# A change to a kernel

A Trainium2 kernel in raw Bass. Each change is traced through the code before it is run; then its result is given, and at the end why.

## The inputs

From the reference program:

~~~python
kernel_name = 'mk_flamingo_gated_d4_seqx_r4_de1ee5'
~~~

The reference program's inputs, by name, type and shape:

~~~text
x: float32 [8, 256, 256]
ctx_1024: float32 [8, 256, 256]
mask_Bx1xSxS2_ik1: int32 [8, 1, 256, 256]
g_xattn: float32 [4]
g_ffn: float32 [4]
L0_ffn_routing_token: float32 [256]
L0_ffn_light_gamma: float32 [256]
L0_ffn_light_w1: float32 [256, 128]
L0_ffn_light_b1: float32 [128]
L0_ffn_light_w2: float32 [128, 256]
L0_ffn_light_b2: float32 [256]
L0_ffn_heavy_gamma: float32 [256]
L0_ffn_heavy_w1: float32 [256, 1024]
L0_ffn_heavy_b1: float32 [1024]
L0_ffn_heavy_w2: float32 [1024, 256]
L0_ffn_heavy_b2: float32 [256]
L1_xattn_Wq: float32 [256, 256]
L1_xattn_bq: float32 [256]
L1_xattn_Wk: float32 [256, 256]
L1_xattn_bk: float32 [256]
L1_xattn_Wv: float32 [256, 256]
L1_xattn_bv: float32 [256]
L1_xattn_Wo: float32 [256, 256]
L1_xattn_bo: float32 [256]
L1_ffn_Wr: float32 [256, 8]
L1_ffn_W1: float32 [8, 256, 1024]
L1_ffn_b1: float32 [8, 1024]
L1_ffn_W2: float32 [8, 1024, 256]
L1_ffn_b2: float32 [8, 256]
L2_xattn_W_q: float32 [256, 256]
L2_xattn_W_k: float32 [256, 256]
L2_xattn_W_v: float32 [256, 256]
L2_xattn_W_o: float32 [256, 256]
L2_xattn_b_o: float32 [256]
L2_ffn_norm_weight: float32 [256]
L2_ffn_gate_w: float32 [8, 256]
L2_ffn_w1: float32 [8, 512, 256]
L2_ffn_b1: float32 [8, 512]
L2_ffn_w2: float32 [8, 256, 512]
L2_ffn_b2: float32 [8, 256]
L3_xattn_Wq: float32 [256, 256]
L3_xattn_bq: float32 [256]
L3_xattn_Wkv: float32 [256, 512]
L3_xattn_bkv: float32 [512]
L3_xattn_Wo: float32 [256, 256]
L3_xattn_bo: float32 [256]
L3_ffn_w1: float32 [1024, 256]
L3_ffn_conv_w: float32 [1024, 1, 3]
L3_ffn_conv_b: float32 [1024]
L3_ffn_w2: float32 [256, 1024]
~~~

## The kernel

This version passes the check below. Parts that the changes do not touch are left out, as marked.

~~~python
from contextlib import ExitStack
import numpy as np
import concourse.bass as bass
from concourse import mybir
F32 = mybir.dt.float32
F32R = mybir.dt.float32r
BF16 = mybir.dt.bfloat16
I32 = mybir.dt.int32
U32 = mybir.dt.uint32
ALU = mybir.AluOpType
ACT = mybir.ActivationFunctionType
AX = mybir.AxisListType
ds = bass.ds
P = 128
B, S, D = 8, 256, 256
HEADS, DH = 16, 16
T = B * S
TILES = T // P
KC = D // P
GROUPS = T // 512
PAIRS = HEADS // 2
STEPS = B * PAIRS
QUADS = STEPS // 2
LAYERS = 4
EXPERTS = 8
SCALE = 1.0 / DH ** 0.5
LN_EPS = 1e-5
RMS_EPS = 1e-6
STACK = 3 * DH + 1
MAXROW = 3 * DH
SLOTS = 4
KEY, TIMES_V, BACK = 3, 4, 5
LAG = 4 * KEY + 1
PROJ_IN = {1: 32, 2: 64, 3: 96}
MASKED = -2.0 ** 100
MAGIC = 1.5 * 2.0 ** 23
NJ = {0: 9, 1: 8, 2: 4}
NT = 2 * T // P + EXPERTS - 1
RING = 4096
BIAS = D + 8 * P
W0 = KC * 9 * P + 9 * D
FED = {0: T // P, 1: 2 * T // P, 2: 2 * T // P, 3: T // P}
AHEAD = 8
LATE = (AHEAD, AHEAD + 5, T // P + AHEAD, 2 * T // P + 2, NT)
PLACES = {1: 3, 2: 5}
CUTS = 4
SPLITS = CUTS * EXPERTS
ROUTE = 17
PLANNED = 59
BY_GROUP = (0, 4, 6)
HALVES = (3, 5)
HALF = {3: 7, 5: 9}
OUT = {0: B, 1: B, 2: B, 3: B}
Q3P = 12
V_STEPS = (0, 6, 13, 17)
MASK_STEPS = (2, 4, 8, 11, 15, 19)
W0_STEPS = (15, 16, 17, 18, 19, 20, 21)
W0_CUTS = 2
LIGHT = 9
TURNS = {5: 2, 7: 3}
# ... lines 61 to 74 left out
def build(nc, io, upto=8):
    ctx = ExitStack()
    with ctx:
        def sb(name, shape, dt=F32, stack=ctx):
            return stack.enter_context(nc.sbuf_tensor(name, shape, dt))
        def sem(name, n=None):
            if n is None:
                return ctx.enter_context(nc.semaphore(name))
            return [ctx.enter_context(nc.semaphore(f"{name}{i}")) for i in range(n)]
# ... lines 84 to 89 left out
        wproj = sb("wproj", [P, 4, KC, D])
        ident = sb("ident", [P, P])
# ... lines 92 to 98 left out
        sml = sb("sml", [P, 12, TILES])
        s1 = sb("s1", [P, TILES])
        bob = sb("bob", [P, D])
        wg = sb("wg", [P, KC, EXPERTS])
        gt = sb("gt", [P, 16, TILES])
        eq = sb("eq", [P, 2, TILES, 8])
        picked = sb("picked", [P, TILES, 8], BF16)
        ones_b = sb("ones_b", [P, P], BF16)
        tri_b = sb("tri_b", [P, P], BF16)
        scan = sb("scan", [P, 2, TILES, 8])
        escan = sb("escan", [P, 4, 8])
        posf = sb("posf", [P, 2, TILES])
        tile_e = sb("tile_e", [P, 3, NT])
        table = sb("table", [1, 3, NT], I32)
        upto_e = sb("upto_e", [1, 8], I32)
        gone = sb("gone", [P, 2])
        iotas = sb("iotas", [P, P])
        tri = sb("tri", [P, P])
        zero = sb("zero", [P, 1])
        pad_row = sb("pad_row", [P, NT])
        q3 = sb("q3", [P, 8])
        ws = ExitStack()
        wslot = sb("wslot", [P, 2, 4096], F32, ws)
        wslots = wslot[:].rearrange("p s n -> p (s n)")
        def col(name, i=0, parts=P):
            return cols[0:parts, COLS[name][0] + i:COLS[name][0] + i + 1]
        at = ExitStack()
        stack = sb("stack", [P, SLOTS, 2, PAIRS, S], F32R, at)
        k_parts = stack[:, SLOTS - 1].rearrange("p q c n -> p (q c n)").rearrange("p (r h c n) -> p r h c n", r=2, h=2, c=KC)
        q_parts = sb("q_parts", [P, 2, 2, KC, 512], F32R, at)
        vpad = sb("vpad", [P, TILES, HEADS * (DH + 1) + 16], F32, at)
        mt = sb("mt", [8, 4, P], F32R, at)
        probs = sb("probs", [P, 4, 512], F32, at)
        pvs = sb("pvs", [P, 2, 256], F32, at)
        rc = sb("rc", [P, 2, 2, 4], F32, at)
        def k_hi(g):
            return k_parts[:, g % 2, 0]
        def k_lo(g):
            return k_parts[:, g % 2, 1]
        def q_lo(g):
            return q_parts[:, g % 2, 0]
        def q_hi(g):
            return q_parts[:, g % 2, 1]
        def v_heads(t, n):
            return vpad[:, t:t + n, 0:HEADS * (DH + 1)].rearrange("p t (h d) -> p t h d", d=DH + 1)
        oTs = probs
        at.close()
        ft = ExitStack()
        f0 = ExitStack()
        w0p = sb("w0p", [P, 2, 2, W0 // 2], F32R, f0)
        x0h = sb("x0h", [P, KC, T], F32R, f0)
        x0l = sb("x0l", [P, KC, T], F32R, f0)
# ... lines 151 to 155 left out
        f0.close()
        f3 = ExitStack()
# ... lines 158 to 165 left out
        f3.close()
        ws.close()
        fs = ExitStack()
        weights = sb("weights", [P, 3, 2, RING], F32R, fs)
        xn2 = sb("xn2", [P, 2, 4, D], F32, fs)
        rs = ExitStack()
        lgT = sb("lgT", [8, 512], F32, rs)
        rs.close()
# ... lines 174 to 186 left out
        fs.close()
# ... lines 188 to 213 left out
        def share(l):
            return 2 * KC * NJ[l] * P
# ... lines 216 to 223 left out
        def bias_row(l):
            return D + NJ[l] * P
# ... lines 226 to 228 left out
        yg = wslots.rearrange("p (r d) -> p r d", d=D)
        stage_i = wproj[:].rearrange("p w c n -> p (w c n)").bitcast(I32).rearrange("p (b m n) -> p b m n", b=2, m=2)
        mask_b = wslots[:, 4096:8192].bitcast(BF16).rearrange("p (b m n) -> p b m n", b=B, m=2)
        v_in = wslots[:, 0:4096].rearrange("p (t d) -> p t d", d=D)
# ... lines 233 to 242 left out
        parts = nc.dram_tensor("qk_parts", (2, 2, 2 * DH, PAIRS, T), F32, kind="Internal").ap()
        PS = ctx.enter_context(nc.psum_tensor("PS", [P, 8, 512], F32))
# ... lines 245 to 255 left out
        qhi_done, qlo_done, v_done = sem("qhi_done"), sem("qlo_done"), sem("v_done")
        k_out, q_out = sem("k_out", 2), sem("q_out", 2)
        stack_in = sem("stack_in", SLOTS)
        mt_done, row_in = sem("mt_done"), sem("row_in", 4)
        nat_mm, max_done = sem("nat_mm"), sem("max_done")
        maxT_mm = sem("maxT_mm")
        sc_mm, exp_done = sem("sc_mm"), sem("exp_done")
# ... lines 263 to 269 left out
        w0_in, w0b_in, w_in, wg_in = sem("w0_in"), sem("w0b_in"), sem("w_in", 2), sem("wg_in")
# ... lines 271 to 323 left out
        def _(sp):
            def load_ctx(g):
                sp.dma_start(ctx_at(g), io["ctxT"][:, g * 512:(g + 1) * 512].rearrange("(c p) t -> p c t", p=P)
                             ).then_inc(ctx_in[g], 16)
            for g in range(GROUPS):
                sp.dma_start(x_res[:, 4 * g:4 * g + 4, :],
                             io["x"][g * 512:(g + 1) * 512, :].rearrange("(t p) d -> p t d", p=P)).then_inc(x_in[g], 16)
                if g == 0:
                    sp.dma_start(ident[:], io["ident"]).then_inc(const_in, 16)
                    sp.dma_start(cols[:], io["cols"]).then_inc(const_in, 16)
                load_ctx(g)
            def store_k(l, g):
                sp.wait_ge(khi_done, GROUPS * l + g + 1)
                sp.wait_ge(klo_done, GROUPS * l + g + 1)
                for r, part in enumerate((k_hi(g), k_lo(g))):
                    sp.dma_start(rows_of(1, r, g), part.bitcast(F32)).then_inc(k_out[g % 2], 16)
            def store_q(l, g):
                sp.wait_ge(qhi_done, GROUPS * l + g + 1)
                sp.wait_ge(qlo_done, GROUPS * l + g + 1)
                for r, part in enumerate((q_hi(g), q_lo(g))):
                    sp.dma_start(rows_of(0, r, g), part.bitcast(F32)).then_inc(q_out[g % 2], 16)
            def load_ternary():
                sp.wait_ge(y_done[2], 16)
                sp.dma_start(wslot[:, 0, 0:2048].rearrange("p (c h) -> p c h", c=KC),
                             io["W1_3"].rearrange("(c p) h -> p c h", p=P)).then_inc(w0_in, 16)
                sp.dma_start(wslot[:, 1, 0:2048].rearrange("p (j d) -> p j d", d=D),
                             io["W2_3"].rearrange("(j p) d -> p j d", p=P)).then_inc(w0_in, 16)
            def load_proj(l):
                sp.wait_ge(xo_done[l - 1], B)
                sp.dma_start(wproj[:], io[f"wproj_{l}"].rearrange("w (c p) n -> p w c n", p=P)
                             ).then_inc(wproj_in, 16)
                sp.dma_start(bob[:], io[f"bo_{l}"]).then_inc(wproj_in, 16)
            for l in lo_l:
                if l in (1, 2):
                    if l == 2:
                        sp.wait_ge(lg_mm, GROUPS + 1)
                    sp.dma_start(wg[:], io[f"wg_{l}"].rearrange("(c p) e -> p c e", p=P)).then_inc(wg_in, 16)
                if l == 0:
                    def load_mask(b):
                        for m, name in enumerate(("mask", "maskT")):
                            sp.dma_start(stage_i[:, b % 2, m].rearrange("p (a n) -> p a n", a=2),
                                         io[name][b * S:(b + 1) * S, :].rearrange("(a p) n -> p a n", p=P)
                                         ).then_inc(mask_in[b % 2], 16)
                    for b in range(2):
                        load_mask(b)
                if l == 0:
                    def load_v(g):
                        sp.dma_start(v_in[:, 4 * g:4 * g + 4, :],
                                     io["ctx"][g * 512:(g + 1) * 512, :].rearrange("(t p) d -> p t d", p=P)).then_inc(x_in[g], 16)
                    for g in range(GROUPS):
                        if g == 2:
                            load_v(0)
                            sp.wait_ge(mask_done, 1)
                            load_mask(2)
                        store_k(0, g)
                        store_q(0, g)
                    sp.wait_ge(mask_done, 2)
                    load_mask(3)
                    for g in range(1, GROUPS):
                        load_v(g)
                elif l == 1:
                    for g in range(GROUPS):
                        store_k(l, g)
                    for g in range(GROUPS):
                        store_q(l, g)
                else:
                    for g in range(GROUPS):
                        store_k(l, g)
                    if l == 3:
                        load_ternary()
                    for g in range(GROUPS):
                        store_q(l, g)
                if l == 0:
                    for b in range(4, B):
                        sp.wait_ge(mask_done, b - 1)
                        load_mask(b)
                if l == 0:
                    w1 = wslots[:, 0:KC * NJ[0] * P].rearrange("p (c h) -> p c h", c=KC)
                    w2 = wslots[:, KC * NJ[0] * P:W0].rearrange("p (j d) -> p j d", d=D)
                    for k, n in enumerate(W0_STEPS):
                        if k == 0:
                            sp.wait_ge(v_done, GROUPS - 1)
                        if k == 4:
                            sp.wait_ge(v_done, GROUPS)
                        sp.wait_ge(sc_mm, 4 * (n - KEY))
                        if k < 4:
                            h = slice(k % 2 * W0 // 8, (k % 2 + 1) * W0 // 8)
                            sp.dma_start(w1[:, k // 2, h], io["W1_0"][k // 2 * P:(k // 2 + 1) * P, h]).then_inc(w0_in, 16)
                        else:
                            j = 3 * (k - 4)
                            sp.dma_start(w2[:, j:j + 3, :],
                                         io["W2_0"][j * P:(j + 3) * P, :].rearrange("(j p) d -> p j d", p=P)).then_inc(w0b_in, 16)
                if not ffn(l):
                    continue
                if l == 0:
                    sp.wait_ge(xo_done[0], B)
                    sp.dma_start(b2b[:], io["b2_0"]).then_inc(later_in, 16)
                    for g in range(GROUPS):
                        load_ctx(g)
                    load_proj(1)
                    sp.dma_start(xt[0:P], io["ctx"][0:P, :]).then_inc(later_in, 16)
                    sp.dma_start(tri[:], io["tri"]).then_inc(later_in, 16)
                    sp.dma_start(iotas[:], io["iotas"]).then_inc(later_in, 16)
                if l in (1, 2):
                    sp.wait_ge(xo_done[l], B)
                    for g in range(GROUPS):
                        sp.wait_ge(xn_ready, GROUPS * (2 * l + 1) + g + 1)
                        sp.dma_start(xt[P + g * 512:P + (g + 1) * 512, :].rearrange("(t p) d -> p t d", p=P), xn_slot(2 * l + 1, g)
                                     ).then_inc(xt_out, 16)
                    n0 = NT * (l - 1)
                    def load_tile(i, p):
                        sp.wait_ge(xg_mm, n0 + i - AHEAD + 1 if i < AHEAD + 2 else n0 + i - 1)
                        sp.dma_start(xg[:, p], home(i)).then_inc(xg_in[p], 16)
                    for i in range(AHEAD, NT):
                        if i in LATE:
                            n = LATE.index(i)
                            sp.wait_ge(*landed(l, n))
                        load_tile(i, i % 2)
# ... lines 442 to 453 left out
            if upto == 8:
                for g in range(GROUPS):
                    sp.wait_ge(y_done[3], 4 * (g + 1))
                    sp.dma_start(io["out"].rearrange("(t p) d -> p t d", p=P)[:, 4 * g:4 * g + 4, :],
                                 x_res[:, 4 * g:4 * g + 4, :]).then_inc(out_done, 16)
                sp.wait_ge(out_done, 16 * GROUPS)
            else:
# ... lines 461 to 464 left out
                sp.dma_start(io["out"].rearrange("(t p) d -> p t d", p=P), x_res[:]).then_inc(out_done, 16)
                sp.wait_ge(out_done, 16)
        @block.gpsimd
        def _(pool):
# ... lines 469 to 473 left out
            def load_expert(l, e):
                slot, h = e % 2, NJ[l] * P
                nc.gpsimd.dma_start(w_raw(l, e)[:, 0:KC * h].rearrange("p (c h) -> p c h", c=KC),
                                    io[f"W1_{l}"][e * D:(e + 1) * D, :].rearrange("(c p) h -> p c h", p=P)
                                    ).then_inc(w_in[slot], 16)
                nc.gpsimd.dma_start(w_raw(l, e)[:, KC * h:2 * KC * h].rearrange("p (j d) -> p j d", d=D),
                                    io[f"W2_{l}"][e * h:(e + 1) * h, :].rearrange("(j p) d -> p j d", p=P)
                                    ).then_inc(w_in[slot], 16)
            def load_stack(l, b, at):
                of, h = (1, 0)[at // 2], at % 2
                if at == 0 and b >= SLOTS:
                    pool.wait_ge(sc_mm, 2 * STEPS * l + 2 * PAIRS * (b - SLOTS + 1))
                if at == 0 and b == SLOTS - 1:
                    for g in range(GROUPS):
                        pool.wait_ge(*stored(k_out, l, g))
                if at == 0 and b < SLOTS:
                    nc.gpsimd.dma_start(stack[MAXROW:MAXROW + 65:64, b % SLOTS, 1].rearrange("p c n -> p (c n)"),
                                        io["ones_rows"]).then_inc(stack_in[b % SLOTS], 16)
                pool.wait_ge(*stored((q_out, k_out)[of], l, b // 2))
                rows = lambda r, n: stack[64 * h + DH * r:64 * h + DH * (r + n), b % SLOTS, of]
                part = parts[of, h][:, :, b * S:(b + 1) * S]
                first, both = (0, 1) if of else (2, 0)
                nc.gpsimd.dma_start(rows(first, 1), part[0:DH]).then_inc(stack_in[b % SLOTS], 16)
                nc.gpsimd.dma_start(rows(both, 2), part).then_inc(stack_in[b % SLOTS], 16)
            def scale_bo(l):
                pool.wait_ge(wproj_in, PROJ_IN[l])
                pool.wait_ge(gates, 1)
                nc.gpsimd.tensor_scalar(bob[:], bob[:], tg[:, l:l + 1], None, ALU.mult).then_inc(bias_scaled, 1)
            def add_bo(l, b):
                if b == 0:
                    pool.wait_ge(bias_scaled, 2 + l)
                    pool.wait_ge(xn_ready, GROUPS * (2 * l + 1))
                x = x_res[:, 2 * b:2 * b + 2, :]
                nc.gpsimd.tensor_tensor(x, x, bob[:].unsqueeze(1).broadcast_to([P, 2, D]), ALU.add).then_inc(bias_added, 1)
            def scale_w1(c):
                if c == 0:
                    pool.wait_ge(w0_in, 64)
                w1 = wslots[:, 0:KC * NJ[0] * P].rearrange("p (c h) -> p c h", c=KC)
                nc.gpsimd.tensor_scalar(w1[:, c, 0:P], w1[:, c, 0:P], col("gamma_l", c), None, ALU.mult).then_inc(w0_scaled, 1)
                nc.gpsimd.tensor_scalar(w1[:, c, P:], w1[:, c, P:], col("gamma_h", c), None, ALU.mult).then_inc(w0_scaled, 1)
            def lows(half, q):
                n = W0 // 2 // W0_CUTS
                at = slice(q * n, (q + 1) * n)
                pool.wait_ge(w0h_done, W0_CUTS * half + q + 1)
                pool.wait_ge(sc_mm, 2 * PAIRS * (6 + half))
                nc.gpsimd.tensor_tensor(w0p[:, half, 1, at], wslots[:, half * W0 // 2 + q * n:half * W0 // 2 + (q + 1) * n],
                                        w0p[:, half, 0, at].bitcast(F32), ALU.subtract).then_inc(w0l_done, 1)
            def put_rows(l, n):
                j, c, b = QUADS * l + n, 2 * n % PAIRS, 2 * n // PAIRS
                pool.wait_ge(mt_done, j + 1)
                nc.gpsimd.dma_start(stack[MAXROW:MAXROW + 65:64, b % SLOTS, 0, c:c + 2, :].rearrange("p c n -> p (c n)"),
                                    mt[:, j % 4, :]).then_inc(row_in[j % 4], 16)
            for l in lo_l:
                if l:
                    pool.wait_ge(*fed(l - 1))
                    pad_v()
                if l in (1, 2) and ffn(l):
                    if l == 1:
                        pool.wait_ge(y_mm[0], GROUPS * NJ[0])
                        pool.wait_ge(sc_mm, 2 * STEPS)
                    else:
                        pool.wait_ge(y_done[1], FED[1])
                    for e in range(2):
                        load_expert(l, e)
                if l == 0:
                    def make_mask(b):
                        pool.wait_ge(mask_in[b % 2], 32 * (b // 2 + 1))
                        nc.gpsimd.tensor_scalar(mask_b[:, b], stage_i[:, b % 2], 0.0, MASKED, ALU.is_equal, ALU.mult
                                                ).then_inc(mask_done, 1)
                    def take_v(g):
                        pool.wait_ge(x_in[g], 32)
                        nc.gpsimd.tensor_copy(v_heads(4 * g, 4)[:, :, :, 0:DH],
                                              v_in[:, 4 * g:4 * g + 4, :].rearrange("p t (h d) -> p t h d", d=DH)
                                              ).then_inc(v_done, 1)
                    make_mask(0)
                    for at in range(4):
                        load_stack(0, 0, at)
                    make_mask(1)
                else:
                    for at in range(4):
                        load_stack(l, 0, at)
                for at in range(3):
                    load_stack(l, 1, at)
                for n in range(QUADS):
                    put_rows(l, n)
                    if l and n == 3:
                        scale_bo(l)
                    if l and 4 <= n < 4 + B:
                        add_bo(l, n - 4)
                    if (n + 7) // 4 < B:
                        load_stack(l, (n + 7) // 4, (n + 3) % 4)
                    if l == 0 and n in V_STEPS:
                        take_v(V_STEPS.index(n))
                    if l == 0 and n in MASK_STEPS:
                        make_mask(2 + MASK_STEPS.index(n))
                    if l == 0 and ffn(0) and n in (22, 23):
                        scale_w1(n - 22)
                    if l == 0 and ffn(0) and n in (29, 30):
                        lows(0, n - 29)
                if l == 3 and ffn(3):
                    pool.wait_ge(o_done, QUADS * 4)
                    for j, c in enumerate(CONV_PE):
                        for tap in range(3):
                            nc.gpsimd.tensor_scalar(diag(j, tap), ident[:], col("conv_w", tap * NJ3 + c), None, ALU.mult
                                                    ).then_inc(diag_done, 1)
                if l == 0 and ffn(0):
                    for q in range(W0_CUTS):
                        lows(1, q)
                    pool.wait_ge(later_in, 64)
                    nc.gpsimd.tensor_tensor(b2b[:, 0, :], b2b[:, 0, :], b2b[:, 1, :], ALU.add).then_inc(bias_scaled, 1)
                    pool.wait_ge(bias_scaled, 1)
                    nc.gpsimd.tensor_scalar(b2b[:, 0, :], b2b[:, 0, :], tg[:, 4:5], None, ALU.mult).then_inc(bias_scaled, 1)
# ... lines 586 to 593 left out
                if l in (1, 2) and ffn(l):
                    n = 2 * KC * NJ[l] * P
                    def load_biases(e):
                        nc.gpsimd.dma_start(biases(l, e), io[f"b_{l}"][e * P:(e + 1) * P, :]).then_inc(bias_in, 16)
                    def split(e):
# ... lines 599 to 604 left out
                        for q in range(CUTS):
                            at = slice(q * n // CUTS, (q + 1) * n // CUTS)
# ... lines 607 to 649 left out
                    pool.wait_ge(o_done, QUADS * (l + 1))
                    for h in range(2):
                        pool.wait_ge(ln_v[2 * l + 1], HALF[2 * l + 1] * (h + 1))
                        if h == 1:
                            pool.wait_ge(xo_done[l], B)
# ... lines 655 to 682 left out
        def _(pe):
            pe.wait_ge(const_in, 32)
            def transposes(u, g):
# ... lines 686 to 695 left out
                for c in range(KC):
                    for t in range(4):
                        x = x_res[:, 4 * g + t] if u in HALVES else xn_slot(u, g)[:, t]
                        mm = pe.transpose(PS[:, at + c, t * P:(t + 1) * P], x[:, c * P:(c + 1) * P], ident[:])
                mm.then_inc(xT_mm, 1)
            def keys_values(l, g):
# ... lines 702 to 708 left out
                for oc in range(KC):
                    for kc in range(KC):
                        mm = pe.matmul(PS[:, 2 + oc, :], wproj[:, 1, kc, oc * P:(oc + 1) * P], ctx_at(g)[:, kc, :],
                                       start=(kc == 0), stop=(kc == KC - 1))
                mm.then_inc(k_mm, 1)
                if g:
                    pe.wait_ge(v_done, GROUPS * l + g)
                for t in range(4):
                    for kc in range(KC):
                        mm = pe.matmul(PS[:, 4 + t // 2, (t % 2) * D:(t % 2 + 1) * D],
                                       ctx_at(g)[:, kc, t * P:(t + 1) * P], wproj[:, 2, kc, :],
                                       start=(kc == 0), stop=(kc == KC - 1))
                mm.then_inc(v_mm, 1)
            def queries(l, g):
# ... lines 723 to 726 left out
                if at == 4:
                    pe.wait_ge(v_done, GROUPS * (l + 1))
                if g:
                    same = [n for n in range(g) if q_bank(l, n) == at]
                    if same:
                        pe.wait_ge(qlo_done, GROUPS * l + same[-1] + 1)
                for oc in range(KC):
                    for kc in range(KC):
                        mm = pe.matmul(PS[:, at + oc, :], wproj[:, 0, kc, oc * P:(oc + 1) * P],
                                       xnT[:, kc, ds(g * 512, 512)], start=(kc == 0), stop=(kc == KC - 1))
                mm.then_inc(q_mm, 1)
            def project(l):
                if l == 0:
                    for g in range(GROUPS):
                        transposes(0, g)
                    pe.wait_ge(consts, 3)
                    return
                if l == 1:
                    for g in range(GROUPS):
                        if g == GROUPS - 1:
                            transposes(2, 0)
                        keys_values(l, g)
                    for g in range(GROUPS):
                        queries(l, g)
                else:
                    u = 2 * l
                    keys_values(l, 0)
                    keys_values(l, 1)
                    keys_values(l, 2)
                    transposes(u, 0)
                    keys_values(l, 3)
                    queries(l, 0)
                    transposes(u, 1)
                    transposes(u, 2)
                    queries(l, 1)
                    queries(l, 2)
                    transposes(u, 3)
                    queries(l, 3)
            def attend(l):
                for n in range(QUADS + BACK):
                    for m in range(2):
                        units = [4 * n + 2 * m + h for h in range(2)]
                        keyed = [u - LAG for u in units]
                        for u, v in zip(units, keyed):
                            scores(l, u if u < HEADS * B else None, v if 0 <= v < HEADS * B else None)
                        if l == 0:
                            for v in keyed:
                                if 0 <= v < HEADS * B:
                                    mask_key(v)
                        if m == 0:
                            if 1 <= n <= QUADS:
                                max_rows(l, n - 1)
                            if n >= BACK:
                                back(l, n - BACK)
                        elif 0 <= n - TIMES_V < QUADS:
                            times_v(l, n - TIMES_V)
            def scores(l, u, v):
                first = 2 * STEPS * l
                if u is not None:
                    t, h = u // 2, u % 2
                    b, c = t // PAIRS, t % PAIRS
                    if u == 0:
                        pe.wait_ge(qlo_done, GROUPS * (l + 1))
                        pe.wait_ge(klo_done, GROUPS * (l + 1))
                        if l:
                            pe.wait_ge(v_done, GROUPS * (l + 1))
                    if c == 0 and h == 0:
                        loads = sum(x % SLOTS == b % SLOTS for x in range(B)) * l + b // SLOTS + 1
                        pe.wait_ge(stack_in[b % SLOTS], 128 * loads + 16 * (l + 1))
                    if u >= 3:
                        pe.wait_ge(max_done, first + u - 2)
                    elif l and u == 0:
                        pe.wait_ge(max_done, first)
                    nat_rows = slice(64 * h, 64 * h + MAXROW)
                    nat_q, nat_k = stack[nat_rows, b % SLOTS, 0, c], stack[nat_rows, b % SLOTS, 1, c]
                if v is not None:
                    t, h = v // 2, v % 2
                    b, c = t // PAIRS, t % PAIRS
                    if v % 4 == 0:
                        j = QUADS * l + v // 4
                        pe.wait_ge(row_in[j % 4], 16 * (j // 4 + 1))
                    if v >= 3:
                        pe.wait_ge(exp_done, first + v - 2)
                    elif l and v == 0:
                        pe.wait_ge(exp_done, first)
                    key_rows = slice(64 * h, 64 * h + STACK)
                    key_q, key_k = stack[key_rows, b % SLOTS, 0, c], stack[key_rows, b % SLOTS, 1, c]
                for half in range(2):
                    at, to = slice(half * P, (half + 1) * P), slice(half * S, (half + 1) * S)
# ... lines 816 to 819 left out
                    if v is not None:
                        mm = pe.matmul(PS[:, 3 + v % 3, to], key_k[:, at], key_q,
                                       start=(l > 0 or half == 0), stop=(l > 0), skip_group_check=(l == 0))
                        if l and half:
                            mm.then_inc(sc_mm, 1)
            def max_rows(l, n):
                j = QUADS * l + n
                pe.wait_ge(max_done, 4 * j + 4)
                if j:
                    pe.wait_ge(mt_done, j)
                issued = QUADS * l + max(n + 1 - TIMES_V, 0)
                if issued:
                    pe.wait_ge(pv_done, issued)
                pe.transpose(PS[:, 6, S:S + P], nm[:, j % 2, :], ident[:]).then_inc(maxT_mm, 1)
            def mask_key(v):
                t = v // 2
                if v % (2 * PAIRS) == 0:
                    pe.wait_ge(mask_done, t // PAIRS + 1)
                pe.matmul(PS[:, 3 + v % 3, :], bar[:], mask_b[:, t // PAIRS, 1], start=False,
                          stop=True, skip_group_check=True).then_inc(sc_mm, 1)
            def times_v(l, n):
                j, b = QUADS * l + n, 2 * n // PAIRS
                pe.wait_ge(exp_done, 4 * j + 4)
                if l == 0 and n % (QUADS // GROUPS) == 0:
                    pe.wait_ge(v_done, n // (QUADS // GROUPS) + 1)
                if n == 0:
                    if l:
                        pe.wait_ge(v_done, GROUPS * (l + 1))
# ... lines 848 to 850 left out
                pe.wait_ge(mt_done, QUADS * l + min(n + TIMES_V, QUADS))
                for kt in range(2):
                    for strip in range(4):
                        t, h = 2 * n + strip // 2, strip % 2
                        head = 2 * (t % PAIRS) + h
                        mm = pe.matmul(PS[32 * strip:32 * strip + 32, 6, 0:S],
                                       vpad[:, 2 * b + kt, (DH + 1) * head:(DH + 1) * head + 32],
                                       probs_at(t, h)[:, kt * S:(kt + 1) * S],
                                       start=(kt == 0), stop=(kt == 1))
                mm.then_inc(pv_mm, 1)
            def back(l, n):
                j = QUADS * l + n
# ... lines 863 to 865 left out
                for qt in range(2):
                    mm = pe.transpose(PS[:, 7, qt * P:(qt + 1) * P], pvs[:, j % 2, qt * P:(qt + 1) * P], ident[:])
                mm.then_inc(oT_mm, 1)
            def out_transposes(l, b):
                b0, p = B * (l - 1) + b, b % 2
                pe.wait_ge(o_done, QUADS * l + QUADS // B * (b + 1))
                if b >= 2:
                    pe.wait_ge(oTr_done, b0 - 1)
                for kc in range(KC):
                    for qt in range(2):
                        mm = pe.transpose(PS[:, p, kc * 256 + qt * P:kc * 256 + (qt + 1) * P],
                                          onat[:, 2 * b + qt, kc * P:(kc + 1) * P], ident[:])
                mm.then_inc(oTr_mm, 1)
            def out_project(l, b):
                b0, p = B * (l - 1) + b, b % 2
# ... lines 881 to 883 left out
                for qt in range(2):
                    o = PS[:, 2 + p, qt * D:(qt + 1) * D]
                    for kc in range(KC):
                        mm = pe.matmul(o, oTs[:, p, kc * 256 + qt * P:kc * 256 + (qt + 1) * P], wproj[:, 3, kc, :],
                                       start=(kc == 0), stop=(kc == KC - 1))
                mm.then_inc(wo_mm, 1)
            def router_means(l):
                pe.wait_ge(wg_in, 16 * l)
                pe.wait_ge(o_done, QUADS * (l + 1))
# ... lines 893 to 907 left out
            def to_tokens(l, g):
# ... lines 909 to 911 left out
                for t in range(4):
                    mm = pe.transpose(PS[:, logits_bank(g), 8 * t:8 * t + 8], lgT[:, t * P:(t + 1) * P], ident[0:8, 0:8])
# ... lines 914 to 916 left out
            def hidden(n, j):
                q = NJ[0] * n + j
# ... lines 919 to 923 left out
                at, cut = slice(n * 512, (n + 1) * 512), slice(j * P, (j + 1) * P)
# ... lines 925 to 930 left out
            def outputs(n, j):
                nj, p = NJ[0], n % 2
# ... lines 933 to 941 left out
                for t in range(4):
                    o = PS[:, 2 * p + t // 2, (t % 2) * D:(t % 2 + 1) * D]
                    at = slice(t * P, (t + 1) * P)
# ... lines 945 to 949 left out
            def feed():
                todo = [(n, j) for n in range(GROUPS) for j in range(NJ[0])]
# ... lines 952 to 954 left out
                for at, (n, j) in enumerate(todo):
# ... lines 956 to 960 left out
            def sparse(l):
                nj = NJ[l]
                nh = nj // 4
                n0, h0 = NT * (l - 1), NT * (NJ[1] // 4) * (l - 1)
# ... lines 965 to 968 left out
                def a(i, p, turn):
# ... lines 970 to 979 left out
                    for c in range(KC):
                        mm = pe.transpose(PS[:, 0, c * P:(c + 1) * P], tile_in(i, p)[:, c * P:(c + 1) * P], ident[:])
# ... lines 982 to 994 left out
                def d(i):
                    for h in range(nh):
# ... lines 997 to 999 left out
                        for t in range(4):
                            mm = pe.transpose(PS[:, 3 + h, t * P:(t + 1) * P], hn[:, (4 * h + t) * P:(4 * h + t + 1) * P],
                                              ident[:])
# ... lines 1003 to 1055 left out
            def to_rows(bank, column):
                for t in range(4):
                    mm = pe.transpose(PS[:, bank, t * P:(t + 1) * P], column(t).broadcast_to([P, P]), ident[:])
                return mm
            def quantised():
# ... lines 1061 to 1071 left out
                def conv(g, *cs):
                    two = lambda ap: ap.rearrange("p (b t) -> p b t", b=2)
                    for c in cs if g < GROUPS else ():
                        j = CONV_PE.index(c)
# ... lines 1076 to 1079 left out
                        if m >= 2:
                            last = CONV_PE[(m - 2) % len(CONV_PE)]
                            pe.wait_ge(silu_done, len(SILU) * ((m - 2) // len(CONV_PE)) + SILU.index(last) + 1)
                        y, h = two(PS[:, 6 + m % 2, :]), two(hid[:, g % 2, c, :])
                        pe.matmul(y, diag(j, 1), h, start=True, stop=False)
                        pe.matmul(y[:, :, 1:S], diag(j, 0), h[:, :, 0:S - 1], start=False, stop=False)
                        pe.matmul(y[:, :, 0:S - 1], diag(j, 2), h[:, :, 1:S], start=False, stop=True).then_inc(cv_mm, 1)
# ... lines 1087 to 1098 left out
                for g in range(-1, GROUPS):
                    chunk(g + 1, 2, 3)
                    conv(g + 1, 0)
                    if g >= 0:
# ... lines 1103 to 1105 left out
                        for t in range(4):
                            mm = pe.transpose(PS[:, 2, t * P:(t + 1) * P], amx[:, t * P:(t + 1) * P], ident[:])
# ... lines 1108 to 1120 left out
            for l in lo_l:
# ... lines 1122 to 1124 left out
                if l:
                    out_transposes(l, 0)
                    for b in range(B):
                        if b + 1 < B:
                            out_transposes(l, b + 1)
                        if b == 0 and l == 3:
                            pe.wait_ge(o_done, QUADS * (l + 1))
# ... lines 1132 to 1150 left out
                if l:
                    pe.wait_ge(xo_done[l], B)
# ... lines 1153 to 1163 left out
        def _(act):
# ... lines 1165 to 1169 left out
            def half_roots(u, h):
                at, k = slice(8 * h, 8 * h + 8), HALF[u] * h
# ... lines 1172 to 1191 left out
            def values(l, g):
# ... lines 1193 to 1196 left out
                ins.then_inc(v_done, 1)
# ... lines 1198 to 1261 left out
            def exps(l, v):
                if not 0 <= v < HEADS * B:
                    return
                t, h = v // 2, v % 2
                j = QUADS * l + v // 4
                act.wait_ge(sc_mm, 2 * STEPS * l + v + 1)
# ... lines 1268 to 1271 left out
            def take_rows(l, n):
                j = QUADS * l + n
                act.wait_ge(maxT_mm, j + 1)
                if j >= 4:
                    act.wait_ge(row_in[j % 4], 16 * (j // 4))
                nc.scalar.activation(mt[:, j % 4, :], PS[0:8, 6, S:S + P], ACT.Identity).then_inc(mt_done, 1)
            def take_pv(l, n):
                j = QUADS * l + n
# ... lines 1280 to 1282 left out
                nc.scalar.activation(pvs[:, j % 2, :], PS[:, 6, 0:S], ACT.Identity).then_inc(pv_done, 1)
            def light_root(h):
                at = slice(8 * h, 8 * h + 8)
# ... lines 1286 to 1296 left out
            def highs(half, q):
                n = W0 // 2 // W0_CUTS
                if q == 0 and half == 0:
                    act.wait_ge(w0_scaled, 4)
                if q == 0 and half == 1:
                    act.wait_ge(w0b_in, 48)
                act.wait_ge(sc_mm, 2 * PAIRS * (5 + half))
                nc.scalar.activation(w0p[:, half, 0, q * n:(q + 1) * n], wslots[:, half * W0 // 2 + q * n:half * W0 // 2 + (q + 1) * n],
                                     ACT.Identity).then_inc(w0h_done, 1)
            def attend(l):
                for n in range(QUADS + TIMES_V):
                    exps(l, 4 * n - LAG)
                    exps(l, 4 * n - LAG + 1)
                    if 1 <= n <= QUADS:
# ... lines 1311 to 1325 left out
            def take_oT(l, b):
                b0 = B * (l - 1) + b
# ... lines 1328 to 1330 left out
                for kc in range(KC):
                    at = slice(kc * 256, (kc + 1) * 256)
# ... lines 1333 to 1335 left out
            def split_high(l, e, q):
                n, slot = 2 * KC * NJ[l] * P // CUTS, e % 2
                at = slice(q * n, (q + 1) * n)
# ... lines 1339 to 1361 left out
            def feed():
                nj = NJ[0]
# ... lines 1364 to 1375 left out
            def sparse(l):
                nh = NJ[l] // 4
                n0, h0 = NT * (l - 1), NT * (NJ[1] // 4) * (l - 1)
# ... lines 1379 to 1428 left out
            def quantised():
# ... lines 1430 to 1433 left out
                def silu(g, *cs):
                    for c in cs:
                        a = act3[:, g % 2, c, :]
                        if c in CONV_PE:
                            m = len(CONV_PE) * g + CONV_PE.index(c)
                            act.wait_ge(cv_mm, m + 1)
                            nc.scalar.activation(a, PS[:, 6 + m % 2, :], ACT.Silu, bias=col("conv_b", c)).then_inc(silu_done, 1)
                        else:
                            act.wait_ge(cv_done, len(CONV_DVE) * g + CONV_DVE.index(c) + 1)
                            nc.scalar.activation(a, a, ACT.Silu).then_inc(silu_done, 1)
                def sizes(g, c):
                    if c == 0 and g:
                        act.wait_ge(q3_p, Q3P * (g - 1) + 4)
                    act.wait_ge(silu_done, len(SILU) * g + SILU.index(f"{c}:{c + 2}"))
                    nc.scalar.activation(size[:, c:c + 2], act3[:, g % 2, c:c + 2], ACT.Abs).then_inc(silu_done, 1)
                def integers(g):
                    for h in range(2):
# ... lines 1451 to 1453 left out
                        at = slice(h * 256, (h + 1) * 256)
# ... lines 1455 to 1472 left out
            for l in lo_l:
                project(l)
                attend(l)
                if l:
                    for b in range(B):
# ... lines 1478 to 1493 left out
                elif l == 3:
                    for w, of in enumerate((w1q, w2q)):
# ... lines 1496 to 1528 left out
        def _(dve):
# ... lines 1530 to 1559 left out
            def half_variances(u, h):
                at, k = slice(8 * h, 8 * h + 8), HALF[u] * h
# ... lines 1562 to 1589 left out
            def light_variances(h):
                at, k = slice(8 * h, 8 * h + 8), LIGHT * h
# ... lines 1592 to 1616 left out
            def x0_low(g):
                dve.wait_ge(xT_done, g + 1)
                at = slice(g * 512, (g + 1) * 512)
# ... lines 1620 to 1695 left out
            def queries(l, g):
# ... lines 1697 to 1699 left out
                if l == 0:
                    nc.vector.tensor_tensor(q_lo(g), PS[:, 2 * g:2 * g + 2, :], q_hi(g).bitcast(F32), ALU.subtract
                                            ).then_inc(qlo_done, 1)
# ... lines 1703 to 1707 left out
                ins.then_inc(qlo_done, 1)
            def project(l):
                if l == 0:
                    for g in range(GROUPS + 2):
# ... lines 1712 to 1726 left out
                        if g == GROUPS + 1:
                            dve.wait_ge(const_in, 32)
                            nc.vector.tensor_copy(bar[:], ident[:]).then_inc(consts, 1)
# ... lines 1730 to 1743 left out
            def maximum(l, t, h):
# ... lines 1745 to 1750 left out
                if l == 0:
                    b = t // PAIRS
                    if t % PAIRS == 0:
                        dve.wait_ge(mask_done, b + 1)
                    for qt in range(2):
                        row = slice(qt * S, (qt + 1) * S)
# ... lines 1757 to 1763 left out
            def oT(n):
                return PS[:, 7, 0:S].rearrange("p (q h d) -> p q h d", q=2, h=4)
            def reciprocals(l, n):
                j = QUADS * l + n
                dve.wait_ge(oT_mm, j + 1)
                nc.vector.reciprocal(rc[:, j % 2], oT(n)[:, :, :, DH]).then_inc(rc_done, 1)
            def divide(l, n):
                j, b = QUADS * l + n, 2 * n // PAIRS
                dve.wait_ge(rc_done, j + 1)
                at = 64 * (2 * n % PAIRS // 2)
# ... lines 1774 to 1776 left out
            def attend(l):
                for n in range(QUADS + BACK):
                    if n < QUADS:
# ... lines 1780 to 1783 left out
                    if n < QUADS:
# ... lines 1785 to 1787 left out
                    if n < QUADS:
# ... lines 1789 to 1805 left out
            def add_out(l, more):
# ... lines 1807 to 1811 left out
                for b in range(B):
                    dve.wait_ge(wo_mm, B * (l - 1) + b + 1)
                    dve.wait_ge(bias_added, GROUPS + B * (l - 1) + b + 1)
# ... lines 1815 to 1832 left out
                dve.wait_ge(xo_done[l], B)
                for t in range(2):
                    stats(2 * l + 1, 2 * B - 2 + t)
            def split_low(l, e, q):
                n = 2 * KC * NJ[l] * P // CUTS
                at = slice(q * n, (q + 1) * n)
# ... lines 1839 to 1861 left out
            def ternary_sums():
                dve.wait_ge(w0_in, 16 * 6)
# ... lines 1864 to 1866 left out
            def add_out0(b):
                dve.wait_ge(o_done, QUADS // B * b + QUADS // B)
# ... lines 1869 to 1908 left out
            def rows_of_tiles(l, k, first, part, block):
                n = part.shape[1]
                at = slice(first, first + n)
# ... lines 1912 to 1924 left out
            def plan(l):
# ... lines 1926 to 1975 left out
                for m in range(2):
                    at = slice(m * TILES, (m + 1) * TILES)
# ... lines 1978 to 2005 left out
            def plan_late(l):
# ... lines 2007 to 2013 left out
                for m in range(2):
                    at = slice(m * TILES, (m + 1) * TILES)
# ... lines 2016 to 2021 left out
            def sparse(l):
                nh = NJ[l] // 4
                n0, h0 = NT * (l - 1), NT * (NJ[1] // 4) * (l - 1)
# ... lines 2025 to 2039 left out
                def d(i):
                    for h in range(nh):
                        dve.wait_ge(hh_done, h0 + nh * i + h + 1)
                        at = slice(4 * h, 4 * h + 4)
# ... lines 2044 to 2092 left out
            def feed():
                for n in range(GROUPS):
                    for j in range(NJ[0]):
                        q = NJ[0] * n + j
# ... lines 2097 to 2114 left out
            def add_feed(n):
                dve.wait_ge(y_mm[0], NJ[0] * (n + 1))
# ... lines 2117 to 2121 left out
            def quantised():
# ... lines 2123 to 2133 left out
                def taps(g, *cs):
# ... lines 2135 to 2137 left out
                    for c in cs:
                        n = len(CONV_DVE) * g + CONV_DVE.index(c)
                        h, y = two(hid[:, g % 2, c, :]), two(act3[:, g % 2, c, :])
                        dve.wait_ge(tap_done, n + 1)
                        nc.vector.scalar_tensor_tensor(y[:, :, 1:S], h[:, :, 0:S - 1], col("conv_w", c), y[:, :, 1:S],
                                                       ALU.mult, ALU.add).then_inc(cv_v, 1)
                    for c in cs:
                        n = len(CONV_DVE) * g + CONV_DVE.index(c)
                        h, y = two(hid[:, g % 2, c, :]), two(act3[:, g % 2, c, :])
                        dve.wait_ge(cv_v, n + 1)
                        nc.vector.scalar_tensor_tensor(y[:, :, 0:S - 1], h[:, :, 1:S], col("conv_w", 2 * NJ3 + c),
                                                       y[:, :, 0:S - 1], ALU.mult, ALU.add).then_inc(cv_done, 1)
# ... lines 2150 to 2167 left out
                for g in range(GROUPS):
                    q = lambda n: q3g[:, g % 2, n, :]
                    a = act3[:, g % 2]
                    dve.wait_ge(silu_done, len(SILU) * g + SILU.index("2:4") + 1)
                    then(nc.vector.tensor_tensor(size[:, 0:2], size[:, 0:2], size[:, 2:4], ALU.max))
                    dve.wait_ge(silu_done, len(SILU) * g + SILU.index("4:6") + 1)
                    then(nc.vector.tensor_tensor(size[:, 0:2], size[:, 0:2], size[:, 4:6], ALU.max))
                    dve.wait_ge(silu_done, len(SILU) * g + SILU.index("6:8") + 1)
# ... lines 2176 to 2186 left out
                    for h in range(2):
                        at = slice(h * 256, (h + 1) * 256)
                        nc.vector.tensor_tensor(a[:, :, at], a[:, :, at], PS[:, 3, at].unsqueeze(1).broadcast_to([P, NJ3, 256]),
                                                ALU.mult).then_inc(q3_p, 1)
                    for h in range(2):
                        at = slice(h * 256, (h + 1) * 256)
# ... lines 2193 to 2201 left out
            for l in lo_l:
                project(l)
                attend(l)
                if l == 0:
                    add_out0(B - 1)
                    x0_low(0)
                    stats_out0(B - 1)
# ... lines 2209 to 2231 left out
def constants():
    return {"ones_rows": np.ones((2, PAIRS * S), np.float32), "ident": np.eye(P, dtype=np.float32),
            "tri": np.triu(np.ones((P, P), np.float32), 1),
            "iotas": np.ascontiguousarray(np.broadcast_to(np.arange(P, dtype=np.float32), (P, P)))}
def layout(a):
# ... lines 2237 to 2241 left out
    by_row = np.arange(D).reshape(PAIRS, 2, DH).transpose(1, 2, 0).ravel()
    heads = lambda v: columns(v[by_row])
    proj = lambda wq, wk, wv, wo: c(np.stack([wq[:, by_row], wk[by_row][:, by_row], wv[by_row], wo]))
# ... lines 2245 to 2251 left out
        np.arange(P, dtype=np.float32).reshape(P, 1),
    ]
    ctx = a["ctx_1024"].reshape(T, D)
    mask = a["mask_Bx1xSxS2_ik1"].reshape(B, S, S)
    out = constants()
    out.update({
        "x": c(a["x"].reshape(T, D)), "ctx": c(ctx), "ctxT": c(ctx.T[by_row]),
        "mask": c(mask.reshape(T, S)), "maskT": c(mask.transpose(0, 2, 1).reshape(T, S)),
# ... lines 2260 to 2265 left out
        "W1_0": c(np.concatenate([a["L0_ffn_light_w1"], a["L0_ffn_heavy_w1"]], axis=1)),
        "W2_0": c(np.concatenate([a["L0_ffn_light_w2"], a["L0_ffn_heavy_w2"]], axis=0)),
        "b2_0": rows(np.stack([a["L0_ffn_light_b2"], a["L0_ffn_heavy_b2"]]), P),
# ... lines 2269 to 2277 left out
def kernel(**inputs):
# ... lines 2279 to 2282 left out
    io = {name: nc.dram_tensor(name + "_dram", a.shape, mybir.dt.from_np(a.dtype), kind="ExternalInput").ap()
          for name, a in arrays.items()}
    io["out"] = nc.dram_tensor("out_dram", (T, D), F32, kind="ExternalOutput").ap()
    build(nc, io)
    got = run_bass_kernel_spmd(nc, [{name + "_dram": a for name, a in arrays.items()}], core_ids=[0])
    return got.results[0]["out_dram"].reshape(B, S, D)
~~~

## The check

Each version is built for the chip and then run in the instruction-level simulator with its race detector on. The run must end, and the outputs must be finite and agree with the reference within bounds. A version can fail by a data race, a semaphore race, a deadlock, NaN or inf, wrong values, a read of memory that it has not written, or a refusal by the build. The simulator fills memory that was never written with NaN and refuses most reads of bytes that still belong to an earlier tile. The race detector takes semaphore waits and drains, with what follows from them, as order. Queue order serves between TensorE's matmuls and transposes, except in the row-tile case below; on another engine it does not order a compute instruction's write after an earlier compute instruction's read, whatever the distance. It also counts as data races, when nothing orders them, two engines on one PSUM bank and 32-partition quadrant, reads included; two matmuls from different row tiles of one tiling mode into one bank and quadrant; and two Pool instructions in which different Q7 cores both read or both write the same 16 partitions, the cores being counted from each operand's start partition. A wait on an engine's compute instruction covers its earlier compute instructions. Most reads of SBUF or PSUM bytes last written under another tensor's name are refused, padding included.

## Change 1, to the kernel above

~~~diff
--- before.py
+++ after.py
@@ -122,6 +122,9 @@
         wslots = wslot[:].rearrange("p s n -> p (s n)")
         def col(name, i=0, parts=P):
             return cols[0:parts, COLS[name][0] + i:COLS[name][0] + i + 1]
+        bits = ExitStack()
+        stack_bits = sb("stack_bits", [P, SLOTS, 2, PAIRS, S], F32, bits)
+        bits.close()
         at = ExitStack()
         stack = sb("stack", [P, SLOTS, 2, PAIRS, S], F32R, at)
         k_parts = stack[:, SLOTS - 1].rearrange("p q c n -> p (q c n)").rearrange("p (r h c n) -> p r h c n", r=2, h=2, c=KC)
@@ -353,6 +356,25 @@
                 sp.dma_start(wproj[:], io[f"wproj_{l}"].rearrange("w (c p) n -> p w c n", p=P)
                              ).then_inc(wproj_in, 16)
                 sp.dma_start(bob[:], io[f"bo_{l}"]).then_inc(wproj_in, 16)
+            def put_rows(l, n):
+                j, c, b = QUADS * l + n, 2 * n % PAIRS, 2 * n // PAIRS
+                sp.wait_ge(mt_done, j + 1)
+                sp.dma_start(stack_bits[MAXROW:MAXROW + 65:64, b % SLOTS, 0, c:c + 2, :].rearrange("p c n -> p (c n)"),
+                             mt[:, j % 4, :].bitcast(F32)).then_inc(row_in[j % 4], 16)
+            def load_w0(k):
+                w1 = wslots[:, 0:KC * NJ[0] * P].rearrange("p (c h) -> p c h", c=KC)
+                w2 = wslots[:, KC * NJ[0] * P:W0].rearrange("p (j d) -> p j d", d=D)
+                if k == 0:
+                    sp.wait_ge(v_done, GROUPS - 1)
+                if k == 4:
+                    sp.wait_ge(v_done, GROUPS)
+                if k < 4:
+                    h = slice(k % 2 * W0 // 8, (k % 2 + 1) * W0 // 8)
+                    sp.dma_start(w1[:, k // 2, h], io["W1_0"][k // 2 * P:(k // 2 + 1) * P, h]).then_inc(w0_in, 16)
+                else:
+                    j = 3 * (k - 4)
+                    sp.dma_start(w2[:, j:j + 3, :],
+                                 io["W2_0"][j * P:(j + 3) * P, :].rearrange("(j p) d -> p j d", p=P)).then_inc(w0b_in, 16)
             for l in lo_l:
                 if l in (1, 2):
                     if l == 2:
@@ -393,26 +415,14 @@
                         load_ternary()
                     for g in range(GROUPS):
                         store_q(l, g)
-                if l == 0:
-                    for b in range(4, B):
+                for n in range(QUADS):
+                    put_rows(l, n)
+                    if l == 0 and n - 2 in MASK_STEPS[:B - 4]:
+                        b = 4 + MASK_STEPS.index(n - 2)
                         sp.wait_ge(mask_done, b - 1)
                         load_mask(b)
-                if l == 0:
-                    w1 = wslots[:, 0:KC * NJ[0] * P].rearrange("p (c h) -> p c h", c=KC)
-                    w2 = wslots[:, KC * NJ[0] * P:W0].rearrange("p (j d) -> p j d", d=D)
-                    for k, n in enumerate(W0_STEPS):
-                        if k == 0:
-                            sp.wait_ge(v_done, GROUPS - 1)
-                        if k == 4:
-                            sp.wait_ge(v_done, GROUPS)
-                        sp.wait_ge(sc_mm, 4 * (n - KEY))
-                        if k < 4:
-                            h = slice(k % 2 * W0 // 8, (k % 2 + 1) * W0 // 8)
-                            sp.dma_start(w1[:, k // 2, h], io["W1_0"][k // 2 * P:(k // 2 + 1) * P, h]).then_inc(w0_in, 16)
-                        else:
-                            j = 3 * (k - 4)
-                            sp.dma_start(w2[:, j:j + 3, :],
-                                         io["W2_0"][j * P:(j + 3) * P, :].rearrange("(j p) d -> p j d", p=P)).then_inc(w0b_in, 16)
+                    if l == 0 and n in W0_STEPS:
+                        load_w0(W0_STEPS.index(n))
                 if not ffn(l):
                     continue
                 if l == 0:
@@ -518,11 +528,6 @@
                 pool.wait_ge(sc_mm, 2 * PAIRS * (6 + half))
                 nc.gpsimd.tensor_tensor(w0p[:, half, 1, at], wslots[:, half * W0 // 2 + q * n:half * W0 // 2 + (q + 1) * n],
                                         w0p[:, half, 0, at].bitcast(F32), ALU.subtract).then_inc(w0l_done, 1)
-            def put_rows(l, n):
-                j, c, b = QUADS * l + n, 2 * n % PAIRS, 2 * n // PAIRS
-                pool.wait_ge(mt_done, j + 1)
-                nc.gpsimd.dma_start(stack[MAXROW:MAXROW + 65:64, b % SLOTS, 0, c:c + 2, :].rearrange("p c n -> p (c n)"),
-                                    mt[:, j % 4, :]).then_inc(row_in[j % 4], 16)
             for l in lo_l:
                 if l:
                     pool.wait_ge(*fed(l - 1))
@@ -555,7 +560,7 @@
                 for at in range(3):
                     load_stack(l, 1, at)
                 for n in range(QUADS):
-                    put_rows(l, n)
+                    pool.wait_ge(mt_done, QUADS * l + n + 1)
                     if l and n == 3:
                         scale_bo(l)
                     if l and 4 <= n < 4 + B:
~~~

### Trace

1. The hunks in order:
   - Allocation: adds `stack_bits`, `[P, SLOTS, 2, PAIRS, S]` F32, opened on `bits` and closed just before `stack` is opened.
   - SP helpers: `put_rows` now on SP, destination `stack_bits`, source `mt[:, j % 4, :].bitcast(F32)`, semaphores `mt_done` and `row_in[j % 4]`. `load_w0(k)` holds the W0 loads on `w0_in`/`w0b_in`, without the `sc_mm` wait.
   - SP layer body: a loop over 32 quads calls `put_rows`, loads masks 4 to 7 at `n - 2 in MASK_STEPS[:B - 4]`, and calls `load_w0` at `n in W0_STEPS`.
   - Pool helper `put_rows` removed.
   - Pool loop: the call becomes `pool.wait_ge(mt_done, QUADS * l + n + 1)`.

2. Space and address. `stack_bits` takes 4*2*8*256*4 = 65536 bytes per partition. `bits.close()` frees it, then `stack` of the same size is the next allocation, so both names cover the same bytes and the peak does not grow. An index in one names the same address in the other. The sharing is evidently what the write through `stack_bits` relies on.

3. Is the new DMA legal on SP? The Trainium skill's DMA page says that a cast needs SWDGE and that a float32r destination always casts. The source is `.bitcast(F32)` and the destination is a tensor declared F32, so there is no cast. Sizes: source 8 partitions * 128 = 1024 elements; destination partitions 48 and 112, two columns of 256 each, 2*512 = 1024. Partition stepping is only in dim 0. Descriptors are few. The operand itself is legal.

4. Can SP and Pool wait on each other in layer 0? `MASK_STEPS[:4]` is (2, 4, 8, 11), so the SP loads come at n = 4, 6, 10, 13 for b = 4, 5, 6, 7, with waits `mask_done` >= 3, 4, 5, 6.
   - Pool makes mask 2 at n=2 (value 3), mask 3 at n=4 (4), mask 4 at n=8 (5), mask 5 at n=11 (6). Each wait is met by a Pool step at or before the SP step.
   - Pool needs mask 4 at n=8, loaded after SP's n=4; mask 5 at 11, loaded at 6; mask 6 at 15, loaded at 10; mask 7 at 19, loaded at 13.
   - Pool's own steps wait on `mt_done`, which ACT raises after `maxT_mm`; `row_in` comes from SP, never from Pool.
   - DVE needs `mask_done` 5 at n=16 for b=4, and Pool has it at n=8.
   No cycle appears.

5. Are the W0 loads safe without `sc_mm >= 4 * (n - KEY)`? `W0` is 2*9*128 + 9*256 = 4608.
   - k = 0..3 run at n = 15..18 and write columns 0..2303. `v_done >= 3` covers `v_in` groups 0..2, columns 0..3071; Pool takes group 2 at n=13.
   - k = 4..6 run at n = 19, 20, 21 after `v_done >= 4`; Pool takes group 3 at n=17.
   - k = 6 has j = 6 and writes columns 3840..4607. Columns 4096..4607 are `mask_b[:, 0]`, 512 words. Is that mask still being read? SP has passed `mt_done >= 22` in `put_rows(0, 21)`. That follows `maxT_mm` 22, issued in the PE loop at n=22, after key units up to about 4*22-13+1 = 76; batch 0 ends at v=15. The same transpose waited for `max_done` 88, and DVE's batch 0 ends at 16. A wait on an engine's compute instruction covers its earlier compute instructions, so the readers are ordered.

6. Did the move lose order for reused stack slots? On Pool, `put_rows` for b=4 stood behind `pool.wait_ge(sc_mm, ...)` in `load_stack`. On SP, `put_rows(0, 16)` waits for `mt_done` 17, hence for `maxT_mm` 17 in the PE loop at n=17, where key reads reach v = 56 or so. Batch 0 in slot 0 ended at 15. That orders the write after the old reads.
   For slot 3, at n=12, `k_parts` shares the bytes and SP's `store_k` DMAs read them. `max_rows` 12 follows PE's `stack_in[3]` wait, and those loads follow Pool's wait on `stored(k_out, l, g)` for all g. The overwrite is ordered after the stores.

7. Do counts on `row_in` and the reuse of `mt` hold? Each DMA adds 16 to `row_in[j % 4]`. ACT, before rewriting `mt` slot j % 4, waits `row_in[j % 4] >= 16 * (j // 4)`. For j=4 that is 16, the full count of DMA 0, and SP issues DMA 4 only after `mt_done` 5. Two DMAs on one semaphore are never in flight together. PE for j=0 waits 16, for j=31 waits 128; the counts are unchanged.

8. Who wrote the bytes that PE reads, and under which name? `scores` takes `key_rows = slice(64 * h, 64 * h + STACK)` with STACK = 49, so for h=0 partitions 0..48, and for h=1 64..112. `key_q = stack[key_rows, b % SLOTS, 0, c]`. Partitions 0..47 come from Pool's `rows(...)` under `stack`. Partition 48 (`MAXROW`) of index 0 comes from `put_rows` alone; `ones_rows` writes only index 1. After the change those bytes are written as `stack_bits[MAXROW:MAXROW + 65:64, b % SLOTS, 0, c:c + 2, :]`.
   For l=0, v=0: PE passes `row_in[0] >= 16`, then issues the matmul with `key_k[:, at], key_q`, whose moving operand includes partition 48 of slot 0, index 0, column 0. Those bytes were last written under the name `stack_bits`, while the read is through `stack`. The check refuses such a read.

9. Does any later write under `stack` restore the name before the read? Pool's `load_stack` writes rows 0..47 and 64..111 of index 0, never 48 or 112. For slot 3, `k_parts` writes precede the row. Nothing lies between `row_in` and the matmul. The printed aliases `k_parts`, `wslots`, `stage_i` and `mask_b` are views of one tensor and keep its name; `stack_bits` is a separate `sb(...)` tensor. The mismatch holds on every schedule, at the first keyed score.

10. Could something fail sooner? `nat_rows` ends at MAXROW and so leaves partition 48 out: the natural scores read only bytes written under `stack`. The DMA source `mt` keeps its name through `.bitcast(F32)`. In layers 1 to 3 the SP loop sits after `store_q`, and PE's first scores need only those stores and Pool's loads, so no earlier wait breaks.

11. Weighing. Synchronisation, slot reuse, mask and weight loads and DMA legality close. The remaining fault is certain: the first key matmul of layer 0 reads partition 48 through `stack` when its bytes belong to `stack_bits`. The forecast is a refused read of memory holding another tensor's data.

Verdict before the run: it reads memory that it has not written, or goes out of bounds (chance of passing: 4 in 100).

### Result

The version read memory that it had not written, or went out of bounds.

~~~text
RuntimeError: Attempt to read data for sbuf tensor stack (id: 41) accessed memory that's potentially conflicting with
  - stack_bits (line 79, 
~~~

## Trying a fix

Steps 8 and 9 found this: `stack` (id 41) is the tensor being read and `stack_bits` (line 79) the conflicting owner of rows 48 and 112; the message is cut after that line number. A repair must keep F32 for SP while writing under the name `stack`, so the view is bitcast.

~~~diff
--- before.py
+++ after.py
@@ -123,7 +123,4 @@
         def col(name, i=0, parts=P):
             return cols[0:parts, COLS[name][0] + i:COLS[name][0] + i + 1]
-        bits = ExitStack()
-        stack_bits = sb("stack_bits", [P, SLOTS, 2, PAIRS, S], F32, bits)
-        bits.close()
         at = ExitStack()
         stack = sb("stack", [P, SLOTS, 2, PAIRS, S], F32R, at)
@@ -360,5 +357,5 @@
                 j, c, b = QUADS * l + n, 2 * n % PAIRS, 2 * n // PAIRS
                 sp.wait_ge(mt_done, j + 1)
-                sp.dma_start(stack_bits[MAXROW:MAXROW + 65:64, b % SLOTS, 0, c:c + 2, :].rearrange("p c n -> p (c n)"),
+                sp.dma_start(stack[MAXROW:MAXROW + 65:64, b % SLOTS, 0, c:c + 2, :].rearrange("p c n -> p (c n)").bitcast(F32),
                              mt[:, j % 4, :].bitcast(F32)).then_inc(row_in[j % 4], 16)
             def load_w0(k):
~~~

The bytes of partitions 48 and 112 now belong to `stack`, and both DMA sides are F32, so SP needs no cast. `stage_i` already shows a bitcast view as an SP destination. Address, counts and space are unchanged. The risk is a build rule on F32R matmul inputs written by a plain F32 DMA, or an ordering fault that the refused read hid; steps 4 to 7 speak against the latter. Chance of passing: 72 in 100.

The patched version passed the check.

The run confirms that the plain F32 view of `stack` is accepted as SP's destination and that the refused read hid no other fault that the check finds; the patched version was not run on a chip. The transfer keeps its addresses, data and waits, so the patch only quiets the check, and it gives up nothing of the change. "A repair must keep F32 for SP" holds only while SP issues the DMA. No other printed write goes through `stack_bits`.

## Why change 1 failed

The deciding rule is in the check's statement: most reads of SBUF or PSUM bytes last written under another tensor's name are refused. Before the change Pool's `put_rows` wrote `stack` itself from `mt`, both F32R, so the name of writer and reader was the same. A float32r destination always casts and a cast needs SWDGE (the Trainium skill's DMA page); a view with `.bitcast(F32)` meets that on SP without a second tensor.

A chip keeps no tensor names. The transfer copies 1024 four-byte words to the same addresses behind the same `mt_done` and `row_in` waits, so on the printed code only the checker objects; not run on a chip.

The trace in hindsight. Step 8 decided it, and step 9 holds too. One step is false in its words: step 10 says "PE's first scores need only those stores and Pool's loads", but `scores` at u = 0 of layers 1 to 3 also waits on `v_done`, `klo_done`, `qlo_done` and `max_done`; none of these is raised by SP's new loop, so the conclusion stands. The message bears out step 2, which said that the two names cover the same bytes. The patched version keeps the mask order of step 4 and goes without the `sc_mm` wait of step 5, and it passed, which agrees with both steps.

To carry over. When a change writes part of a buffer through a second tensor allocated over the same bytes, for instance to dodge a dtype rule on a DMA, list every read of those bytes and check that the last write before it used the reader's tensor name. A bitcast view of the reader's own tensor keeps the name.
